# A change to a kernel

A Trainium2 kernel in raw Bass for eight cores. Each change is traced through the code before it is run; then its result is given, and at the end why.

## The inputs

From the reference program:

~~~python
kernel_name = 'mk_recurrent_d1_jaxref_1024_2796e7'
def setup_inputs(seed: int = 0):
    np.random.seed(seed)
    _w = jnp.asarray
    def _L0_attn_setup():
        import jax, jax.numpy as jnp
        import numpy as np
        PALACE_N = 64
        PALACE_BLOCK = 8
        def _palace_base():
            pid = jnp.arange(PALACE_N) // PALACE_BLOCK
            intra = pid[:, None] == pid[None, :]
            return jnp.where(intra, 1.0, 0.5).astype(jnp.float32)
        def _get_mask(T, inter_palace_weight):
            base = _palace_base()
            ii = jnp.arange(T) % PALACE_N
            base_T = base[ii[:, None], ii[None, :]]
            intra = (base_T == 1.0).astype(jnp.float32)
            inter = (base_T < 1.0).astype(jnp.float32)
            return intra + jax.nn.sigmoid(inter_palace_weight) * inter
        key = jax.random.key(seed)
        ks = jax.random.split(key, 5)
        B, T, D = (4, 2048, 1024)
        x = jax.random.normal(ks[0], (B, T, D), dtype=jnp.float32)
        s = 1.0 / np.sqrt(D)
        Wq = jax.random.normal(ks[1], (D, D), dtype=jnp.float32) * s
        Wk = jax.random.normal(ks[2], (D, D), dtype=jnp.float32) * s
        Wv = jax.random.normal(ks[3], (D, D), dtype=jnp.float32) * s
        inter_palace_weight = jnp.float32(0.1)
        return {'x': x, 'Wq': Wq, 'Wk': Wk, 'Wv': Wv, 'inter_palace_weight': inter_palace_weight}
    _L0_attn_in = _L0_attn_setup()
    def _L0_ffn_setup():
        import jax, jax.numpy as jnp
        import numpy as np
        EPS = 1e-05
        def _quantize(W):
            gamma = jnp.mean(jnp.abs(W))
            return jnp.clip(jnp.round(W / (gamma + EPS)), -1.0, 1.0)
        key = jax.random.key(seed)
        k_x, k_w1, k_b1, k_w2, k_b2 = jax.random.split(key, 5)
        n_embd = 1024
        d_ff = 4 * n_embd
        B, S = (4, 4096)
        bound1 = 1.0 / np.sqrt(n_embd)
        bound2 = 1.0 / np.sqrt(d_ff)
        x = jax.random.normal(k_x, (B, S, n_embd), dtype=jnp.float32)
        W1 = jax.random.uniform(k_w1, (d_ff, n_embd), jnp.float32, -bound1, bound1)
        b1 = jax.random.uniform(k_b1, (d_ff,), jnp.float32, -bound1, bound1)
        W2 = jax.random.uniform(k_w2, (n_embd, d_ff), jnp.float32, -bound2, bound2)
        b2 = jax.random.uniform(k_b2, (n_embd,), jnp.float32, -bound2, bound2)
        return {'x': x, 'W1': W1, 'b1': b1, 'W2': W2, 'b2': b2}
    _L0_ffn_in = _L0_ffn_setup()
    _d = {
        "L0_attn_x": _L0_attn_in["x"],
        "L0_attn_Wq": _L0_attn_in["Wq"],
        "L0_attn_Wk": _L0_attn_in["Wk"],
        "L0_attn_Wv": _L0_attn_in["Wv"],
        "L0_attn_inter_palace_weight": _L0_attn_in["inter_palace_weight"],
        "L0_ffn_W1": _L0_ffn_in["W1"],
        "L0_ffn_b1": _L0_ffn_in["b1"],
        "L0_ffn_W2": _L0_ffn_in["W2"],
        "L0_ffn_b2": _L0_ffn_in["b2"],
    }
    _x0 = _d["L0_attn_x"]
    _d["L0_attn_x"] = jax.random.normal(jax.random.fold_in(jax.random.key(seed), 1), (8, 2048, 1024), dtype=_x0.dtype)
    del _x0
    return _d
~~~

## The kernel

This version passes the check below.

~~~python
import contextlib
import numpy as np
import concourse.bass as bass
import concourse.mybir as mybir
from concourse.bass_utils import run_bass_kernel_spmd
F32 = mybir.dt.float32
BF16 = mybir.dt.bfloat16
AF = mybir.ActivationFunctionType
ALU = mybir.AluOpType
AX = mybir.AxisListType
T, D, F = 2048, 1024, 4096
H, HD = 16, 64
HP = H // 2
DC = D // 128
KC = T // 128
TS = T // 512
NQ = 4
FCQ = F // NQ // 128
NITP = HP * TS
NGR = NITP * KC // 2
NGAM = F * D // (128 * 2048)
ARENA = 209152
XR = 8
PR = 11
TR = 5
NRAW = 8
QR = 3
SR = 2
GR = 3
HR = 3
EARLY = 5
NWARM = 12
KX = 13
ER = 8
RR = 20
PRE = [("K", 0, 0), ("Q", 0), ("K", 0, 1), ("K", 0, 2)]
PRE_AT = dict(zip((7, 9, 11, 14), PRE))
FFN = []
for _q in range(NQ):
    FFN += [("F1", _q, fc, ts) for fc in range(FCQ) for ts in range(TS)]
    FFN += [("F2", _q, dc, ts) for dc in range(DC) for ts in range(TS)]
F_OF = {u: i for i, u in enumerate(FFN)}
THR_SLOT = (25, 65)
FFN_FROM = 29
NVIS = NGR // 4
def build_slots():
    slot = [None] * NGR
    for i in range(1, NITP):
        slot[8 * i - (6 if i <= 6 else 10)] = ("Q", i)
    for hp in range(1, HP):
        for ts, back in enumerate((17, 15, 12, 9)):
            assert slot[32 * hp - back] is None
            slot[32 * hp - back] = ("K", hp, ts)
    for k in range(2):
        assert slot[THR_SLOT[k]] is None
        slot[THR_SLOT[k]] = ("THR", k)
    free = [g for g in range(NGR) if slot[g] is None]
    vs = [("V0", KX), ("K", 0, TS - 1)] + [("V0", tc) for tc in range(KX + 1, KC)] + [("V", tc) for tc in range(KC)]
    fs = list(FFN)
    for g in free:
        if vs:
            slot[g] = vs.pop(0)
        elif g >= FFN_FROM:
            slot[g] = fs.pop(0)
    return slot, fs
SLOT, TAIL = build_slots()
UNITS = PRE + [u for u in SLOT if u is not None] + TAIL
NPRE = len(PRE)
NATT = len(UNITS) - len(TAIL)
U_OF = {u: i for i, u in enumerate(UNITS)}
LASTF2 = [("F2", NQ - 1, dc, ts) for dc in range(DC) for ts in range(TS)]
IN_PE = {u for n, u in enumerate(LASTF2) if n % 2 == 1 or n >= len(LASTF2) - 2}
def den_turn(v):
    return v < 2 * NRAW or (v % 2 == 0 and v // 2 > NRAW)
def plan_banks():
    bank, before = {}, {}
    for i, u in enumerate(PRE):
        bank[u], before[u] = 6 + i % 2, PRE[i - 2] if i >= 2 else None
    free = [(5, None), (bank[PRE[-2]], PRE[-2]), (bank[PRE[-1]], PRE[-1])]
    for g in range(NGR + 1):
        if g < NGR and SLOT[g] is not None:
            bank[SLOT[g]], before[SLOT[g]] = free.pop(0)
        if g >= 2 and SLOT[g - 2] is not None:
            free.append((bank[SLOT[g - 2]], SLOT[g - 2]))
        if g == NGR:
            free.append((bank[SLOT[g - 1]], SLOT[g - 1]))
        if g >= 4 and g % 4 == 0 and den_turn(g // 4 - 1):
            d = ("DEN", g // 4 - 1)
            bank[d], before[d] = free.pop(0)
            free.append((bank[d], d))
    d = ("DEN", NVIS)
    bank[d], before[d] = free.pop(0)
    free.append((bank[d], d))
    last = dict(free)
    for n, u in enumerate(TAIL):
        bank[u], before[u] = n % 8, TAIL[n - 8] if n >= 8 else last.get(n)
    return bank, before
BANK, BEFORE = plan_banks()
ON_ACT = {u for u in TAIL if u[0] == "F1"} | {u for u in PRE if u[0] == "K"} | IN_PE | {("Q", i) for i in range(NRAW + 2, NITP)}
EV_AT = {}
_n = [0, 0]
for _u in UNITS:
    _n[_u in ON_ACT] += 1
    EV_AT[_u] = _n[_u in ON_ACT]
NQZ = len(FFN) // 4
LOOP_OF = {SLOT[g]: g + 2 for g in range(NGR) if SLOT[g] is not None}
THR_EV = [LOOP_OF["THR", k] for k in range(2)]
def plan_quantising():
    at, full = {}, set()
    g = THR_EV[0]
    for n in range(NQZ):
        for part in range(2):
            if n == 8 and part == 0:
                g = max(g, THR_EV[1])
            if part == 1 and n >= QR:
                if FFN[4 * (n - QR) + 3] not in LOOP_OF:
                    return at, n
                g = max(g, LOOP_OF[FFN[4 * (n - QR) + 3]])
            if n > 0:
                while g in full or g % 8 == 6 or (g >= 8 * NRAW and g % 4 == 2):
                    g += 1
            if g > NGR:
                return at, n
            at.setdefault(g, []).append((n, part))
            full.add(g)
    return at, NQZ
QZ_AT, NQZ_ATT = plan_quantising()
def room(g):
    left = 56 if g >= 4 and g % 4 == 0 else 21
    if g >= 2 and SLOT[g - 2] is not None:
        left -= 14 if SLOT[g - 2][0] == "Q" else 7
    if g >= 8 and g % 8 == 0:
        left -= 18
    if g >= 8 and g % 8 == 6:
        left -= 10
    for n, part in QZ_AT.get(g, []):
        left -= 13 if part else 7
    return max(left, 0)
GAM_AT = {}
for _k, _from in enumerate((0, THR_SLOT[0] - 1)):
    _loops = range(_from, THR_SLOT[_k] - 1)
    _all, _sum, _i = sum(room(g) for g in _loops), 0, 0
    for _g in _loops:
        _sum += room(_g)
        while (_i + 1) * _all <= _sum * 2 * NGAM:
            GAM_AT.setdefault(_g, []).append(2 * NGAM * _k + _i)
            _i += 1
AHEAD = NQZ - 7
def quant_after(f):
    if f % 4 == 1 and NQZ_ATT <= f // 4 + 2 < AHEAD:
        return f // 4 + 2
    if f % 4 == 3 and 4 * (AHEAD - 8) <= f < 4 * (AHEAD - 1):
        return AHEAD + f // 4 - (AHEAD - 8)
    return None
QZ_ORDER = list(range(NQZ_ATT)) + [quant_after(F_OF[u]) for u in TAIL if quant_after(F_OF[u]) is not None]
assert sorted(QZ_ORDER) == list(range(NQZ))
QZ_POS = {n: i for i, n in enumerate(QZ_ORDER)}
STAGE = []
for _g in range(NGR + 2):
    STAGE += [("gam", i // 2) for i in GAM_AT.get(_g, []) if i % 2 == 0]
    STAGE += [("qz", n) for n, part in QZ_AT.get(_g, []) if part == 0 and n < NQZ_ATT]
for _u in TAIL:
    if quant_after(F_OF[_u]) is not None:
        STAGE.append(("qz", quant_after(F_OF[_u])))
assert len(STAGE) == 2 * NGAM + NQZ
assert all(LOOP_OF.get(FFN[4 * n], NGR + 9) > max(g for g, q in QZ_AT.items() if (n, 1) in q) for n in range(NQZ_ATT))
def perm_for(t):
    pid = (np.arange(t) % 64) // 8
    return np.argsort(pid, kind="stable")
def build_nc():
    nc = bass.Bass("TRN2", target_bir_lowering=False)
    xP = nc.dram_tensor("xP", [T, D], F32, kind="ExternalInput").ap()
    xT = nc.dram_tensor("xT", [D, T], F32, kind="ExternalInput").ap()
    wqd = nc.dram_tensor("wqb", [HP * 128, DC * 128], F32, kind="ExternalInput").ap()
    wkd = nc.dram_tensor("wkb", [HP * 128, DC * 128], F32, kind="ExternalInput").ap()
    wvd = nc.dram_tensor("wvb", [2 * 128, DC * 512], F32, kind="ExternalInput").ap()
    w1d = nc.dram_tensor("w1b", [F, D], F32, kind="ExternalInput").ap()
    w2d = nc.dram_tensor("w2b", [F, D], F32, kind="ExternalInput").ap()
    b1d = nc.dram_tensor("b1r", [128, F // 128], F32, kind="ExternalInput").ap()
    b2d = nc.dram_tensor("b2r", [128, DC], F32, kind="ExternalInput").ap()
    ipwd = nc.dram_tensor("ipw", [128, 1], F32, kind="ExternalInput").ap()
    idd = nc.dram_tensor("ident", [128, 128], BF16, kind="ExternalInput").ap()
    outT = nc.dram_tensor("outT", [D, T], F32, kind="ExternalOutput").ap()
    arena = nc.alloc_sbuf_tensor("arena", [128, ARENA], mybir.dt.uint8).ap()
    def at(off, cols, dtype):
        return arena[0:128, off:off + cols * (2 if dtype == BF16 else 4)].bitcast(dtype)
    vt = at(2 * T, HP * KC * 128, BF16)
    s_of = [at(2 * T * p, T, BF16) for p in range(HP)]
    o = 2 * T + 2 * HP * KC * 128
    o_xn = o
    xn = at(o, DC * T, BF16)
    o += 2 * DC * T
    o_att = o
    qb = [at(o + 2048 * i, 1024, BF16) for i in range(2)]
    o += 4096
    kb = [at(o + 2 * T * i, T, BF16) for i in range(2)]
    o += 4 * T
    pt = [at(o + 2048 * i, 1024, BF16) for i in range(PR)]
    o += 2048 * PR
    tt = [at(o + 2048 * i, 1024, BF16) for i in range(TR)]
    o += 2048 * TR
    dh = tt[0].bitcast(F32)
    wq = at(o, 1024, BF16)
    wk = at(o + 2048, 1024, BF16)
    o += 4096
    un = [at(o + 1024 * i, 512, BF16) for i in range(2)]
    lnd = at(o + 2048, 512, F32)
    rcp = at(o + 4096, 512, BF16)
    o += 5120
    o_xr = o_att + 2048 * (ER + 4)
    xr = [at(o_xr + 2048 * i if i < 4 else o_xn + 2048 * (i - 4), 512, F32) for i in range(RR)]
    sm = [at(o_xr + 2048 * (4 + i), 512, F32) for i in range(3)]
    wa = [at(o_xr + 2048 * (7 + i), 1024, BF16) for i in range(NQZ - AHEAD)]
    assert o_xr + 2048 * (7 + NQZ - AHEAD) <= o
    ot = [at(o_att + 2048 * i, 512, F32) for i in range(ER)]
    cb = [at(o_att + 2048 * (ER + i), 512, F32) for i in range(3)]
    gb = [at(o_att + 2048 * (ER + 3) + 1024 * i, 512, BF16) for i in range(2)]
    assert o_att + 2048 * (ER + 4) <= o
    o_y = o
    y = at(o, DC * T, BF16)
    o += 2 * DC * T
    o_h = o
    h = at(o, FCQ * T, BF16)
    o += 2 * FCQ * T
    gam = [at(o_y + (8192 * i + 16384) % 24576, 2048, F32) for i in range(GR)] + [at(o_h + 8192 * i, 2048, F32) for i in range(HR)]
    wv = [at(o_h + 24576, DC * 512, BF16), at(o_y + 8192 * GR, DC * 512, BF16)]
    xs = [at((o_h if i < 4 else o_y) + 4096 * (i % 4), 1024, F32) for i in range(XR)]
    xh = [at(o_h + 16384 + 2048 * i, 1024, BF16) for i in range(4)]
    stg = [at(o + 4096 * i, 1024, F32) for i in range(SR)]
    o += 4096 * SR
    wz = [at(o + 2048 * i, 1024, BF16) for i in range(QR)]
    o += 2048 * QR
    lt = at(o, 1024, BF16)
    o += 2048
    ident = at(o, 128, BF16)
    o += 256
    b1r = at(o, F // 128, F32)
    o += 128
    b2r = at(o, DC, F32)
    o += 32
    gred = at(o, 4 * NGAM, F32)
    o += 256
    gsum = [at(o + 32 * i, 1, F32) for i in range(2)]
    thr = [at(o + 64 + 32 * i, 1, F32) for i in range(2)]
    thrn = [at(o + 128 + 32 * i, 1, F32) for i in range(2)]
    o += 192
    onesf = at(o, 128, F32)
    o += 512
    ipwt, sge, sgp, sig, epsT = [at(o + 32 * i, 1, F32) for i in range(5)]
    o += 160
    bst = [at(o + 64 * i, 12, F32) for i in range(2)]
    o += 128
    bmv = [at(o + 32 * i, 2, F32) for i in range(4)]
    lnv = [at(o + 128 + 32 * i, 1, F32) for i in range(2)]
    rsd = [at(o + 192 + 32 * i, 1, F32) for i in range(4)]
    o += 320
    ones32 = at(o, 32, BF16)
    o += 64
    ltab = at(o, 1, F32)
    o += 32
    assert o <= ARENA, o
    PS = nc.alloc_psum_tensor("PS", [128, 4096], F32).ap()
    PSh = PS.bitcast(BF16)
    def bank(i):
        return PS[:, 512 * i:512 * (i + 1)]
    def gam_buffer(i):
        return (0, 3, 4, 1, 2, 5)[i % (GR + HR)] if i < NGAM else (i - NGAM) % GR
    GAM_IN = [[i for i in range(2 * NGAM) if gam_buffer(i) == r] for r in range(GR + HR)]
    def gam_turn(i):
        return GAM_IN[gam_buffer(i)].index(i)
    def turned(tc):
        b = 4 if tc == KC - 1 else tc % 2
        return PSh[:, 1024 * b:1024 * (b + 1)]
    def ternary(n):
        return wz[n % QR] if n < AHEAD else wa[n - AHEAD]
    def v_heads(half, kc):
        return vt.rearrange("p (h k c) -> p h k c", h=HP, k=KC)[:, 4 * half:4 * half + 4, kc, :]
    def t_at(g):
        return g - 8 * NRAW + 1
    def den_end(itp):
        return 8 * min(itp + 1, NRAW) + max(itp + 1 - NRAW, 0)
    def rcp_end(itp):
        return 2 * min(itp + 1, NRAW) + max(itp + 1 - NRAW, 0)
    def sums_in(g):
        return tt[(g // 4 % 3, 4, 3, 4)[g % 4]]
    es = contextlib.ExitStack()
    def sem(name):
        return es.enter_context(nc.semaphore(name))
    d_id, d_b1, d_b2, d_ipw = sem("d_id"), sem("d_b1"), sem("d_b2"), sem("d_ipw")
    d_x = [sem(f"d_x{i}") for i in range(XR)]
    d_w0 = [sem(f"d_w0{i}") for i in range(4)]
    d_wv1 = sem("d_wv1")
    d_wq, d_wk = sem("d_wq"), sem("d_wk")
    d_gam = [sem(f"d_gam{i}") for i in range(GR + HR)]
    d_stg = [sem(f"d_stg{i}") for i in range(SR)]
    d_xr = [sem(f"d_xr{i}") for i in range(RR)]
    d_out = [sem(f"d_out{i}") for i in range(ER)]
    p_tr, p_v, p_h, p_u = sem("p_tr"), sem("p_v"), sem("p_h"), sem("p_u")
    p_s, p_pv, p_d = sem("p_s"), sem("p_pv"), sem("p_d")
    a_sg, a_lnv, a_rs, a_xn, a_v = sem("a_sg"), sem("a_lnv"), sem("a_rs"), sem("a_xn"), sem("a_v")
    a_exp, a_ln, a_rc, a_u = sem("a_exp"), sem("a_ln"), sem("a_rc"), sem("a_u")
    a_n, a_dh = sem("a_n"), sem("a_dh")
    v_c, v_sg, v_st, v_mv, v_xh = sem("v_c"), sem("v_sg"), sem("v_st"), sem("v_mv"), sem("v_xh")
    v_u, v_s, v_t = sem("v_u"), sem("v_s"), sem("v_t")
    v_f, v_e, v_x, v_dc, v_d, v_rc = sem("v_f"), sem("v_e"), sem("v_x"), sem("v_dc"), sem("v_d"), sem("v_rc")
    v_gam, v_gs, v_thr, v_lt, v_qz = sem("v_gam"), sem("v_gs"), sem("v_thr"), sem("v_lt"), sem("v_qz")
    v_cb, v_o, a_si = sem("v_cb"), sem("v_o"), sem("a_si")
    def wait_out_of_psum(e, units):
        on_v = [EV_AT[u] for u in units if u not in ON_ACT]
        on_a = [EV_AT[u] for u in units if u in ON_ACT]
        if on_v:
            e.wait_ge(v_u, max(on_v))
        if on_a:
            e.wait_ge(a_u, max(on_a))
    def wait_bank(e, owner):
        if owner is None:
            return
        if owner[0] != "DEN":
            wait_out_of_psum(e, [owner])
        elif owner[1] >= 2 * NRAW:
            e.wait_ge(a_ln, owner[1] // 2)
        elif owner[1] % 2 == 0:
            e.wait_ge(a_dh, owner[1] // 2 + 1)
        else:
            e.wait_ge(v_dc, 2 * (owner[1] // 2) + 1)
    def sync_program(e):
        def weights_to_sum(i):
            src = (w1d if i < NGAM else w2d)[256 * (i % NGAM):256 * (i % NGAM + 1), :]
            r, turn = gam_buffer(i), gam_turn(i)
            if turn >= 1:
                e.wait_ge(v_gam, 2 * (GAM_IN[r][turn - 1] + 1))
            e.dma_start(out=gam[r][:], in_=src.rearrange("(b p) n -> p b n", p=128)).then_inc(d_gam[r], 16)
        for tc in range(KC):
            if tc == 2:
                e.wait_ge(d_w0[0], 16)
            elif tc == 3:
                e.wait_ge(d_w0[1], 16)
            if tc >= XR:
                e.wait_ge(v_xh, tc - XR + 1)
            e.dma_start(out=xs[tc % XR][:], in_=xP[tc * 128:(tc + 1) * 128, :]).then_inc(d_x[tc % XR], 16)
            if tc == 0:
                e.dma_start(out=ident[:], in_=idd[:]).then_inc(d_id, 16)
            if tc == XR + 1:
                e.dma_start(out=ipwt[:], in_=ipwd[:]).then_inc(d_ipw, 16)
        weights_to_sum(0)
        for i in range(1, EARLY):
            e.wait_ge(v_xh, 8 + 2 * i)
            weights_to_sum(i)
        e.wait_ge(p_tr, KC)
        weights_to_sum(EARLY)
        e.dma_start(out=b1r[:], in_=b1d[:]).then_inc(d_b1, 16)
        e.dma_start(out=b2r[:], in_=b2d[:]).then_inc(d_b2, 16)
        for kind, i in STAGE:
            if kind == "gam":
                if i > EARLY:
                    weights_to_sum(i)
            else:
                qi, j = i // 16, i % 16
                row = (qi * 8 + j % 8) * 128
                pos = QZ_POS[i]
                if pos >= SR:
                    e.wait_ge(v_qz, pos - SR + 1)
                e.dma_start(out=stg[pos % SR][:], in_=(w1d if j < 8 else w2d)[row:row + 128, :]
                            ).then_inc(d_stg[pos % SR], 16)
    def gpsimd_program(e):
        for i in range(4):
            e.dma_start(out=wv[0][:, 1024 * i:1024 * i + 1024], in_=wvd[0:128, 1024 * i:1024 * i + 1024]
                        ).then_inc(d_w0[i], 16)
        e.wait_ge(v_xh, 3)
        e.dma_start(out=wk[:], in_=wkd[0:128, :]).then_inc(d_wk, 16)
        e.wait_ge(v_xh, 5)
        e.dma_start(out=wq[:], in_=wqd[0:128, :]).then_inc(d_wq, 16)
        e.wait_ge(v_xh, 9)
        e.dma_start(out=wv[1][:], in_=wvd[128:256, :]).then_inc(d_wv1, 16)
        for hp in range(1, HP):
            e.wait_ge(p_u, U_OF[("K", hp - 1, TS - 1)] + 1)
            e.dma_start(out=wk[:], in_=wkd[hp * 128:(hp + 1) * 128, :]).then_inc(d_wk, 16)
            e.wait_ge(p_u, U_OF[("Q", hp * TS - 1)] + 1)
            e.dma_start(out=wq[:], in_=wqd[hp * 128:(hp + 1) * 128, :]).then_inc(d_wq, 16)
        e.wait_ge(v_s, NITP)
        for i, u in enumerate(LASTF2):
            dc, ts = u[2], u[3]
            if i == 4:
                e.wait_ge(p_u, U_OF[("F1", NQ - 1, FCQ - 1, TS - 1)] + 1)
            if i >= RR:
                e.wait_ge(v_o, i - RR + 1)
            e.dma_start(out=xr[i % RR][:], in_=xT[dc * 128:(dc + 1) * 128, ts * 512:(ts + 1) * 512]
                        ).then_inc(d_xr[i % RR], 16)
    def tensor_program(e):
        def begin(u):
            wait_bank(e, BEFORE[u])
            if u[0] == "V0":
                e.wait_ge(a_xn, u[1] + 1)
            elif u == ("K", 0, TS - 1):
                e.wait_ge(a_xn, KC)
            elif u[0] == "K" and u[2] == 0:
                e.wait_ge(d_wk, 16 * (u[1] + 1))
            elif u[0] == "Q" and u[1] % TS == 0:
                e.wait_ge(d_wq, 16 * (u[1] // TS + 1))
            elif u[0] == "V" and u[1] == 0:
                e.wait_ge(d_wv1, 16)
            elif u[0] == "THR":
                e.wait_ge(v_gs, u[1] + 1)
            elif u[0] == "F1" and u[3] == 0:
                e.wait_ge(v_qz, QZ_POS[F_OF[u] // 4] + 1)
            elif u[0] == "F2":
                qi, dc, ts = u[1], u[2], u[3]
                if ts == 0:
                    e.wait_ge(v_qz, QZ_POS[F_OF[u] // 4] + 1)
                if dc == 0:
                    wait_out_of_psum(e, [("F1", qi, fc, ts) for fc in range(FCQ)])
                if u in IN_PE:
                    wait_out_of_psum(e, [("F2", qi - 1, dc, ts)])
        def stationary(u, c):
            if u[0] in ("V0", "V"):
                return xn[:, c * T + u[1] * 128:c * T + (u[1] + 1) * 128]
            w = {"K": wk, "Q": wq}[u[0]] if u[0] in ("K", "Q") else ternary(F_OF[u] // 4)
            return w[:, c * 128:(c + 1) * 128]
        def moving(u, c):
            if u[0] in ("V0", "V"):
                return wv[u[0] == "V"][:, c * 512:(c + 1) * 512]
            ts = u[1] % TS if u[0] == "Q" else u[-1]
            return (h if u[0] == "F2" else xn)[:, c * T + ts * 512:c * T + (ts + 1) * 512]
        def unit(u):
            begin(u)
            out = bank(BANK[u])
            last = u in IN_PE
            if last:
                dc, ts = u[2], u[3]
                e.matmul(out, ident[:], y[:, dc * T + ts * 512:dc * T + (ts + 1) * 512],
                         start=True, stop=False)
            for c in range(8):
                mm = e.matmul(out, stationary(u, c), moving(u, c),
                              start=(c == 0 and not last), stop=(c == 7))
            mm.then_inc(p_u, 1)
        def row_half(u, hh, c):
            rows = slice(64 * hh, 64 * hh + 64)
            out = bank(BANK[u])
            if u[0] == "THR":
                if c == 7 * hh:
                    mm = e.matmul(out[:, 0:1], onesf[rows, :], gsum[u[1]][rows, :],
                                  start=(hh == 0), stop=(hh == 1), tile_position=(64 * hh, 0))
                    mm.then_inc(p_u if hh == 1 else p_h, 1)
                return
            mm = e.matmul(out, stationary(u, c)[rows, :], moving(u, c)[rows, :],
                          start=(hh == 0 and c == 0), stop=(hh == 1 and c == 7), tile_position=(64 * hh, 0))
            if hh == 0 and c == 7:
                mm.then_inc(p_h, 1)
            if hh == 1 and c == 7:
                mm.then_inc(p_u, 1)
        def slot(g, part):
            upper = SLOT[g] if g < NGR else None
            lower = SLOT[g - 1] if 1 <= g <= NGR else None
            older = SLOT[g - 2] if g >= 2 else None
            for i in range(4 * part, 4 * part + 4):
                if upper is not None:
                    if i == 0:
                        begin(upper)
                    row_half(upper, 0, i)
                if i == 0 and older is not None:
                    row_half(older, 1, 7)
                if i >= 1 and lower is not None:
                    if i == 1:
                        e.wait_ge(p_h, U_OF[lower] - NPRE + 1)
                    row_half(lower, 1, i - 1)
        def transposes(tc):
            e.wait_ge(v_xh, tc + 1)
            if tc >= 2:
                e.wait_ge(a_xn, tc - 1)
            for c in range(DC):
                mm = e.transpose(turned(tc)[:, 128 * c:128 * (c + 1)],
                                 xh[tc % 4][:, c * 128:(c + 1) * 128], ident[:])
            mm.then_inc(p_tr, 1)
        def keep_clock(n):
            for i in range(n):
                e.matmul(bank(4), tt[1][:, 0:128], tt[1][:, 512:1024], start=True, stop=True)
        def v_first(tc):
            e.wait_ge(a_xn, tc + 1)
            if tc >= 2:
                e.wait_ge(a_v, tc - 1)
            for c in range(DC):
                if tc == 0 and c % 2 == 0:
                    e.wait_ge(d_w0[c // 2], 16)
                mm = e.matmul(bank(2 + tc % 2), xn[:, c * T + tc * 128:c * T + (tc + 1) * 128],
                              wv[0][:, c * 512:(c + 1) * 512], start=(c == 0), stop=(c == DC - 1))
            mm.then_inc(p_v, 1)
        def scores(gi):
            itp, kc = gi // KC, gi % KC
            hp, qs, j = itp // TS, itp % TS, kc // 2
            if gi == 0:
                e.wait_ge(a_v, KX)
            if gi == 1:
                e.wait_ge(a_xn, KC - 1)
            if kc == 0:
                wait_out_of_psum(e, [("Q", itp)])
            if kc % 4 == 0 and qs == 0:
                wait_out_of_psum(e, [("K", hp, kc // 4)])
            if gi >= 2:
                e.wait_ge(a_exp, gi - 1)
            for hh in range(2):
                rows = slice(64 * hh, 64 * hh + 64)
                if j // 2 == qs:
                    rhs = qb[itp % 2].rearrange("p (b s c) -> p b s c", b=2, s=2)[rows, :, j % 2, :]
                else:
                    rhs = qb[itp % 2][rows, 256:768]
                mm = e.matmul(bank(2 - 2 * (kc % 2) + hh), kb[hp % 2][rows, kc * 128:(kc + 1) * 128], rhs,
                              start=True, stop=True, tile_position=(64 * hh, 0))
            mm.then_inc(p_s, 1)
        e.wait_ge(v_c, 4)
        e.wait_ge(d_id, 16)
        for tc in range(KC):
            if tc == KC - 1:
                scores(0)
            transposes(tc)
            if tc < 5:
                keep_clock(4 if tc else NWARM)
            if tc < 3:
                v_first(tc)
                keep_clock(4)
            if 4 <= tc <= KX:
                v_first(tc - 1)
            if tc in PRE_AT:
                unit(PRE_AT[tc])
        def pv(v, chunks):
            itp = v // 2
            hp = itp // TS
            for gi in chunks:
                kc = gi % KC
                if kc == 0 and itp >= 1:
                    e.wait_ge(a_n, itp)
                if gi == 0:
                    e.wait_ge(a_xn, KC)
                if gi == NGR:
                    wait_out_of_psum(e, [("V", tc) for tc in range(KC)])
                e.wait_ge(a_exp, gi + 1)
                if KX <= gi < KC:
                    wait_out_of_psum(e, [("V0", gi)])
                for q in range(4):
                    col = 128 * (hp * KC + kc) + 32 * q
                    mm = e.matmul(bank(4)[32 * q:32 * q + 32, :], vt[:, col:col + 32],
                                  pt[gi % PR][:, 512 * (q // 2):512 * (q // 2) + 512],
                                  start=(kc == 0), stop=(kc == KC - 1), tile_position=(0, 32 * q))
                mm.then_inc(p_pv, 1)
        def den(v):
            out = bank(BANK["DEN", v])
            wait_bank(e, BEFORE["DEN", v])
            if v < 2 * NRAW:
                for i in range(4):
                    for q in range(4):
                        mm = e.matmul(out[32 * q:32 * q + 32, :], ones32[:],
                                      pt[(8 * v + 2 * i + q // 2) % PR][:, 512 * (q % 2):512 * (q % 2) + 512],
                                      start=(i == 0), stop=(i == 3), tile_position=(0, 32 * q))
                    mm.then_inc(p_d, 1)
            else:
                e.wait_ge(v_x, v // 2 - NRAW)
                for q in range(4):
                    mm = e.matmul(out[32 * q:32 * q + 32, :], ones32[:],
                                  sums_in(4 * (v - 2))[:, 512 * (q // 2):512 * (q // 2) + 512],
                                  start=True, stop=True, tile_position=(0, 32 * q))
                mm.then_inc(p_d, 1)
        def visit(v):
            pv(v, range(8 * v, 8 * v + 4))
            if den_turn(v):
                den(v)
            pv(v, range(8 * v + 4, 8 * v + 8))
        for g in range(NGR):
            if g >= 1:
                scores(2 * g)
            if g >= 5 and g % 4 == 1:
                visit(g // 4 - 1)
            if g >= 1:
                slot(g - 1, 1)
            scores(2 * g + 1)
            slot(g, 0)
        slot(NGR - 1, 1)
        slot(NGR, 0)
        slot(NGR, 1)
        slot(NGR + 1, 0)
        visit(NVIS - 1)
        den(NVIS)
        for n, u in enumerate(TAIL):
            if n == 0:
                e.wait_ge(a_exp, NITP * KC)
            if n == 4:
                e.wait_ge(a_n, NITP)
            unit(u)
    def scalar_program(e):
        def to_xn(tc):
            e.wait_ge(p_tr, tc + 1)
            e.activation(out=xn.rearrange("p (c t) -> p c t", c=DC)[:, :, tc * 128:(tc + 1) * 128],
                         in_=turned(tc).rearrange("p (c t) -> p c t", c=DC),
                         func=AF.Copy).then_inc(a_xn, 1)
        def to_vt(tc):
            e.wait_ge(p_v, tc + 1)
            e.activation(out=v_heads(0, tc), in_=bank(2 + tc % 2).rearrange("p (h c) -> p h c", h=4),
                         func=AF.Copy).then_inc(a_v, 1)
        def exps(gi):
            b = 1024 - 1024 * (gi % 2)
            e.wait_ge(p_s, gi + 1)
            if gi >= PR:
                e.wait_ge(p_pv, gi - PR + 1)
                old = (gi - PR) // 2
                if old < 8 * NRAW:
                    e.wait_ge(p_d, old + 1)
                else:
                    e.wait_ge(v_t, t_at(old))
            e.activation(out=pt[gi % PR][:], in_=PS[:, b:b + 1024], func=AF.Exp,
                         scale=0.125, bias=-4.0).then_inc(a_exp, 1)
        e.wait_ge(v_c, 1)
        e.activation(out=ltab[:], in_=epsT[:], func=AF.Ln)
        def inverse_deviation(tc):
            e.wait_ge(v_mv, tc + 1)
            e.activation(out=lnv[tc % 2][:], in_=bmv[tc % 4][:, 1:2], func=AF.Ln,
                         bias=epsT[:, 0:1]).then_inc(a_lnv, 1)
            e.wait_ge(a_lnv, tc + 1)
            if tc >= 4:
                e.wait_ge(v_xh, tc - 3)
            e.activation(out=rsd[tc % 4][:], in_=lnv[tc % 2][:], func=AF.Exp, scale=-0.5).then_inc(a_rs, 1)
        def keys(u):
            e.wait_ge(p_u, U_OF[u] + 1)
            e.activation(out=kb[0][:, 512 * u[2]:512 * u[2] + 512], in_=bank(BANK[u]), func=AF.Copy).then_inc(a_u, 1)
        for tc in range(3):
            inverse_deviation(tc)
            to_xn(tc)
        to_vt(0)
        inverse_deviation(3)
        for tc in range(3, KC):
            if tc + 1 < KC:
                inverse_deviation(tc + 1)
            if tc >= 4:
                to_xn(tc - 1)
            if tc < KX + 2:
                to_vt(tc - 2)
            if tc == XR:
                e.wait_ge(d_ipw, 16)
                e.activation(out=sge[:], in_=ipwt[:], func=AF.Exp, scale=-1.0).then_inc(a_sg, 1)
            if tc - 1 in PRE_AT and PRE_AT[tc - 1][0] == "K":
                keys(PRE_AT[tc - 1])
        exps(0)
        to_xn(KC - 1)
        def ln_den(itp):
            if itp < NRAW:
                e.wait_ge(v_d, itp + 1)
                e.activation(out=lnd[0:64, :], in_=lnd[0:64, :], func=AF.Ln).then_inc(a_ln, 1)
            else:
                e.wait_ge(p_d, den_end(itp))
                e.wait_ge(a_rc, rcp_end(itp - 1))
                e.activation(out=lnd[:], in_=bank(BANK["DEN", 2 * itp + 2]), func=AF.Ln).then_inc(a_ln, 1)
        def recip(itp):
            e.wait_ge(a_ln, itp + 1)
            if itp >= 1:
                e.wait_ge(v_s, itp)
            if itp < NRAW:
                for hh in range(2):
                    e.activation(out=rcp[64 * hh:64 * hh + 32, :], in_=lnd[32 * hh:32 * hh + 32, :], func=AF.Exp,
                                 scale=-1.0).then_inc(a_rc, 1)
            else:
                e.activation(out=rcp[:], in_=lnd[:], func=AF.Exp, scale=-1.0).then_inc(a_rc, 1)
        def queries(itp):
            src = bank(BANK["Q", itp])
            e.wait_ge(p_u, U_OF["Q", itp] + 1)
            e.wait_ge(p_s, (itp - 1) * KC)
            e.activation(out=qb[itp % 2][:, 256:768], in_=src, func=AF.Copy, scale=sig[:, 0:1])
            e.activation(out=qb[itp % 2].rearrange("p (a c) -> p a c", a=4)[:, 0:4:3, :],
                         in_=src.rearrange("p (a c) -> p a c", a=2), func=AF.Copy).then_inc(a_u, 1)
        def numerators(itp):
            e.wait_ge(p_pv, (itp + 1) * KC)
            if itp >= 2:
                e.wait_ge(v_s, itp - 1)
            e.activation(out=un[itp % 2][:], in_=bank(4), func=AF.Copy).then_inc(a_n, 1)
        def first_half_den(itp):
            e.wait_ge(p_d, 8 * itp + 4)
            if itp >= 1:
                e.wait_ge(v_d, itp)
            e.activation(out=dh[:], in_=bank(BANK["DEN", 2 * itp]), func=AF.Copy).then_inc(a_dh, 1)
        for gi in range(2 * NGR):
            if gi >= 1:
                exps(gi)
            if gi % 16 == 2 and gi >= 16:
                if NRAW + 2 <= gi // 16 + 1 < NITP:
                    queries(gi // 16 + 1)
                numerators(gi // 16 - 1)
            if gi % 16 == 10 and gi >= 16:
                ln_den(gi // 16 - 1)
            if gi % 16 == 10 and gi // 16 < NRAW:
                first_half_den(gi // 16)
            if gi % 16 == 10 and gi >= 16:
                recip(gi // 16 - 1)
        numerators(NITP - 1)
        ln_den(NITP - 1)
        recip(NITP - 1)
        def send(n):
            dc, ts = LASTF2[n][2], LASTF2[n][3]
            e.wait_ge(v_o, n + 1)
            e.dma_start(out=outT[dc * 128:(dc + 1) * 128, ts * 512:(ts + 1) * 512],
                        in_=ot[n % ER][:]).then_inc(d_out[n % ER], 16)
        e.wait_ge(d_b1, 16)
        for u in TAIL:
            if u[0] == "F1":
                qi, fc, ts = u[1], u[2], u[3]
                e.wait_ge(p_u, U_OF[u] + 1)
                e.activation(out=h[:, fc * T + ts * 512:fc * T + (ts + 1) * 512], in_=bank(BANK[u]),
                             func=AF.Relu, bias=b1r[:, qi * FCQ + fc:qi * FCQ + fc + 1]).then_inc(a_u, 1)
            elif u in LASTF2:
                n = LASTF2.index(u)
                if u in IN_PE:
                    e.wait_ge(p_u, U_OF[u] + 1)
                else:
                    e.wait_ge(v_u, EV_AT[u])
                if n >= 2:
                    e.wait_ge(v_cb, n - 1)
                else:
                    e.wait_ge(v_s, NITP)
                e.activation(out=gb[n % 2][:], in_=bank(BANK[u]) if u in IN_PE else sm[n // 2 % 3],
                             func=AF.Silu).then_inc(a_u if u in IN_PE else a_si, 1)
                if n >= 3:
                    send(n - 3)
        for n in range(len(LASTF2) - 3, len(LASTF2)):
            send(n)
        for i in range(ER):
            e.wait_ge(d_out[i], 16 * (len(LASTF2) // ER))
    def vector_program(e):
        e.memset(epsT[:], 1e-5).then_inc(v_c, 1)
        e.memset(ones32[:], 1.0).then_inc(v_c, 1)
        e.memset(onesf[:], 1.0).then_inc(v_c, 1)
        e.memset(tt[1][:], 0.0).then_inc(v_c, 1)
        def stats(tc):
            e.wait_ge(d_x[tc % XR], 16 * (tc // XR + 1))
            for i in range(2):
                e.bn_stats(out=bst[tc % 2][:, 6 * i:6 * i + 6],
                           in_=xs[tc % XR][:, 512 * i:512 * i + 512]).then_inc(v_st, 1)
            e.wait_ge(v_st, 2 * tc + 2)
            if tc >= 4:
                e.wait_ge(a_lnv, tc - 3)
                e.wait_ge(v_xh, tc - 3)
            e.bn_aggr(out=bmv[tc % 4][:], in_=bst[tc % 2][:]).then_inc(v_mv, 1)
        def normalise(tc):
            e.wait_ge(a_rs, tc + 1)
            e.wait_ge(v_mv, tc + 1)
            if tc >= 4:
                e.wait_ge(p_tr, tc - 3)
            e.tensor_scalar(out=xh[tc % 4][:], in0=xs[tc % XR][:], scalar1=bmv[tc % 4][:, 0:1],
                            scalar2=rsd[tc % 4][:, 0:1], op0=ALU.subtract, op1=ALU.mult).then_inc(v_xh, 1)
        def out_of_psum(u):
            i = U_OF[u]
            src = bank(BANK[u])
            e.wait_ge(p_u, i + 1)
            if u[0] == "K":
                hp, ts = u[1], u[2]
                if hp >= 2:
                    e.wait_ge(p_s, (hp - 1) * TS * KC)
                e.tensor_copy(out=kb[hp % 2][:, ts * 512:(ts + 1) * 512], in_=src).then_inc(v_u, 1)
            elif u[0] == "Q":
                itp = u[1]
                if itp == 0:
                    e.wait_ge(v_sg, 2)
                if itp >= 2:
                    e.wait_ge(p_s, (itp - 1) * KC)
                e.tensor_single_scalar(out=qb[itp % 2][:, 256:768], in_=src, scalar=sig[:, 0:1], op=ALU.mult)
                e.tensor_copy(out=qb[itp % 2].rearrange("p (a c) -> p a c", a=4)[:, 0:4:3, :],
                              in_=src.rearrange("p (a c) -> p a c", a=2)).then_inc(v_u, 1)
            elif u[0] in ("V0", "V"):
                e.tensor_copy(out=v_heads(u[0] == "V", u[1]), in_=src.rearrange("p (h c) -> p h c", h=4)).then_inc(v_u, 1)
            elif u[0] == "THR":
                k = u[1]
                e.tensor_scalar(out=thr[k][:], in0=src[:, 0:1], scalar1=0.5 / (D * F), scalar2=0.5e-5,
                                op0=ALU.mult, op1=ALU.add).then_inc(v_u, 1)
                e.wait_ge(v_u, EV_AT[u])
                e.tensor_single_scalar(out=thrn[k][:], in_=thr[k][:], scalar=-1.0, op=ALU.mult).then_inc(v_thr, 1)
            elif u[0] == "F1":
                qi, fc, ts = u[1], u[2], u[3]
                if F_OF[u] == 0:
                    e.wait_ge(d_b1, 16)
                e.tensor_scalar(out=h[:, fc * T + ts * 512:fc * T + (ts + 1) * 512], in0=src,
                                scalar1=b1r[:, qi * FCQ + fc:qi * FCQ + fc + 1], scalar2=0.0,
                                op0=ALU.add, op1=ALU.max).then_inc(v_u, 1)
            else:
                qi, dc, ts = u[1], u[2], u[3]
                yt = y[:, dc * T + ts * 512:dc * T + (ts + 1) * 512]
                if qi == 0:
                    if (dc, ts) == (0, 0):
                        e.wait_ge(d_b2, 16)
                    e.tensor_single_scalar(out=yt, in_=src, scalar=b2r[:, dc:dc + 1], op=ALU.add).then_inc(v_u, 1)
                elif qi == NQ - 1:
                    n = LASTF2.index(u)
                    e.wait_ge(v_u, EV_AT[("F2", qi - 1, dc, ts)])
                    e.wait_ge(v_s, NITP)
                    if n >= 6:
                        e.wait_ge(a_si, n // 2 - 2)
                    e.tensor_tensor(out=sm[n // 2 % 3][:], in0=yt, in1=src, op=ALU.add).then_inc(v_u, 1)
                else:
                    e.wait_ge(v_u, EV_AT[("F2", qi - 1, dc, ts)])
                    e.tensor_tensor(out=yt, in0=yt, in1=src, op=ALU.add).then_inc(v_u, 1)
        def absolute_sum(i):
            blk, k = i // 2, i // (2 * NGAM)
            r = gam_buffer(blk)
            e.wait_ge(d_gam[r], 16 * (gam_turn(blk) + 1))
            e.tensor_reduce(out=gred[:, i:i + 1], in_=gam[r][:, 1024 * (i % 2):1024 * (i % 2) + 1024],
                            axis=AX.X, op=ALU.add, apply_absolute_value=True).then_inc(v_gam, 1)
            if i % (2 * NGAM) == 2 * NGAM - 1:
                e.wait_ge(v_gam, i + 1)
                e.tensor_reduce(out=gsum[k][:], in_=gred[:, 2 * k * NGAM:2 * (k + 1) * NGAM], axis=AX.X,
                                op=ALU.add).then_inc(v_gs, 1)
        def below(n):
            k = n // 8 % 2
            e.wait_ge(v_thr, k + 1)
            pos = QZ_POS[n]
            e.wait_ge(d_stg[pos % SR], 16 * (pos // SR + 1))
            if pos >= 1:
                e.wait_ge(v_qz, pos)
            e.tensor_single_scalar(out=lt[:], in_=stg[pos % SR][:], scalar=thrn[k][:, 0:1],
                                   op=ALU.is_lt).then_inc(v_lt, 1)
        def quantised(n):
            k = n // 8 % 2
            pos = QZ_POS[n]
            e.wait_ge(v_lt, pos + 1)
            if n >= AHEAD:
                e.wait_ge(v_s, NITP)
            elif n >= QR:
                e.wait_ge(p_u, U_OF[FFN[4 * (n - QR) + 3]] + 1)
            e.scalar_tensor_tensor(out=ternary(n)[:], in0=stg[pos % SR][:], scalar=thr[k][:, 0:1], in1=lt[:],
                                   op0=ALU.is_gt, op1=ALU.subtract).then_inc(v_qz, 1)
        def tile_sum(g):
            s = g - 8 * NRAW
            e.wait_ge(a_exp, 2 * g + 2)
            if g % 4 == 0 and s >= 12:
                if g // 4 % 2 == 1:
                    e.wait_ge(p_d, den_end((g // 4 - 3) // 2))
                else:
                    e.wait_ge(v_x, (g // 4 - 3) // 2 - NRAW + 1)
            if g % 4 == 2 and s >= 4:
                e.wait_ge(v_e, s // 4)
            if g % 2 == 1 and s >= 2:
                e.wait_ge(v_f, s // 2)
            e.tensor_tensor(out=sums_in(g)[:], in0=pt[(2 * g) % PR][:], in1=pt[(2 * g + 1) % PR][:],
                            op=ALU.add).then_inc(v_t, 1)
        def four_sum(g):
            e.wait_ge(v_t, t_at(g + 1))
            e.tensor_tensor(out=sums_in(g)[:], in0=sums_in(g)[:], in1=sums_in(g + 1)[:],
                            op=ALU.add).then_inc(v_f, 1)
        def eight_sum(g):
            e.wait_ge(v_f, (g - 8 * NRAW) // 2 + 2)
            e.tensor_tensor(out=sums_in(g)[:], in0=sums_in(g)[:], in1=sums_in(g + 2)[:],
                            op=ALU.add).then_inc(v_e, 1)
        def sixteen_sum(itp):
            e.wait_ge(v_e, 2 * (itp - NRAW) + 2)
            e.tensor_tensor(out=sums_in(8 * itp)[:], in0=sums_in(8 * itp)[:], in1=sums_in(8 * itp + 4)[:],
                            op=ALU.add).then_inc(v_x, 1)
        def denominators(itp):
            e.wait_ge(p_d, den_end(itp))
            e.wait_ge(a_dh, itp + 1)
            e.tensor_tensor(out=dh[:], in0=dh[:], in1=bank(BANK["DEN", 2 * itp + 1]), op=ALU.add).then_inc(v_dc, 1)
            e.wait_ge(v_dc, 2 * itp + 1)
            if itp >= 1:
                e.wait_ge(a_rc, 2 * itp)
            e.tensor_copy(out=lnd[0:64, :], in_=dh[64:128, :]).then_inc(v_dc, 1)
            e.wait_ge(v_dc, 2 * itp + 2)
            e.tensor_tensor(out=lnd[0:64, :], in0=lnd[0:64, :], in1=dh[0:64, :], op=ALU.add).then_inc(v_d, 1)
        def attended(itp):
            hp, qs = itp // TS, itp % TS
            e.wait_ge(a_rc, rcp_end(itp))
            if itp < NRAW:
                for hh in range(2):
                    e.tensor_copy(out=rcp[64 * hh + 32:64 * hh + 64, :],
                                  in_=rcp[64 * hh:64 * hh + 32, :]).then_inc(v_rc, 1)
                e.wait_ge(v_rc, 2 * itp + 2)
            e.wait_ge(a_n, itp + 1)
            e.tensor_tensor(out=s_of[hp][:, qs * 512:(qs + 1) * 512], in0=un[itp % 2][:],
                            in1=rcp[:], op=ALU.mult).then_inc(v_s, 1)
        def product(n):
            dc, ts = LASTF2[n][2], LASTF2[n][3]
            if LASTF2[n] in IN_PE:
                e.wait_ge(a_u, EV_AT[LASTF2[n]])
            else:
                e.wait_ge(a_si, n // 2 + 1)
            if n == 0:
                e.wait_ge(v_s, NITP)
            if n >= 3:
                e.wait_ge(v_o, n - 2)
            e.tensor_tensor(out=cb[n % 3][:], in0=gb[n % 2][:], in1=s_of[dc][:, ts * 512:(ts + 1) * 512],
                            op=ALU.mult).then_inc(v_cb, 1)
        def result(n):
            e.wait_ge(d_xr[n % RR], 16 * (n // RR + 1))
            if n >= ER:
                e.wait_ge(d_out[n % ER], 16 * (n // ER))
            e.wait_ge(v_cb, n + 1)
            e.tensor_tensor(out=ot[n % ER][:], in0=cb[n % 3][:], in1=xr[n % RR][:], op=ALU.add).then_inc(v_o, 1)
        stats(0)
        for tc in range(KC):
            if 4 <= tc + 1 < KC:
                stats(tc + 1)
            normalise(tc)
            if tc < 3:
                stats(tc + 1)
            if tc == XR + 1:
                e.wait_ge(a_sg, 1)
                e.tensor_single_scalar(out=sgp[:], in_=sge[:], scalar=1.0, op=ALU.add).then_inc(v_sg, 1)
                e.wait_ge(v_sg, 1)
                e.reciprocal(out=sig[:], in_=sgp[:]).then_inc(v_sg, 1)
            if tc - 2 in PRE_AT and PRE_AT[tc - 2][0] == "Q":
                out_of_psum(PRE_AT[tc - 2])
        for g in range(NGR + 2):
            done = SLOT[g - 2] if g >= 2 else None
            sums = 8 * NRAW < g <= NGR
            if sums:
                tile_sum(g - 1)
            if done is not None and done not in ON_ACT:
                out_of_psum(done)
            if sums and g % 2 == 0:
                four_sum(g - 2)
            if sums and g % 4 == 0:
                eight_sum(g - 4)
            if g > 8 * NRAW + 1 and g % 8 == 1:
                sixteen_sum(g // 8 - 1)
            for n, i in enumerate(GAM_AT.get(g, [])):
                if n == 2 and 8 <= g <= 8 * NRAW and g % 8 == 0:
                    denominators(g // 8 - 1)
                absolute_sum(i)
            if 8 <= g <= 8 * NRAW and g % 8 == 0 and len(GAM_AT.get(g, [])) <= 2:
                denominators(g // 8 - 1)
            if g >= 8 and g % 8 == 6:
                attended(g // 8 - 1)
            for n, part in QZ_AT.get(g, []):
                if n < NQZ_ATT:
                    (quantised if part else below)(n)
        for n, u in enumerate(TAIL):
            if n == 4:
                attended(NITP - 1)
            if u not in ON_ACT:
                out_of_psum(u)
            if u in LASTF2:
                n = LASTF2.index(u)
                if n >= 1:
                    product(n - 1)
                if n >= 2:
                    result(n - 2)
            if quant_after(F_OF[u]) is not None:
                below(quant_after(F_OF[u]))
                quantised(quant_after(F_OF[u]))
        result(len(LASTF2) - 2)
        product(len(LASTF2) - 1)
        result(len(LASTF2) - 1)
    with nc.Block() as block:
        block.tensor(tensor_program)
        block.scalar(scalar_program)
        block.vector(vector_program)
        block.sync(sync_program)
        block.gpsimd(gpsimd_program)
    es.close()
    return nc
def _blocks(wT, rows, cols):
    k, n = wT.shape[0] // rows, wT.shape[1] // cols
    return np.ascontiguousarray(wT.reshape(k, rows, n, cols).transpose(2, 1, 0, 3)).reshape(n * rows, k * cols)
def _prep_inputs(x, Wq, Wk, Wv, ipw, W1, b1, W2, b2):
    import ml_dtypes
    perm = perm_for(T)
    wqb = _blocks(np.asarray(Wq, dtype=np.float32).T, 128, 128)
    wkb = _blocks(np.asarray(Wk, dtype=np.float32).T, 128, 128)
    wvb = _blocks(np.asarray(Wv, dtype=np.float32).T, 128, 512)
    w1b = _blocks(np.asarray(W1, dtype=np.float32).T, 128, 128)
    w2T = np.asarray(W2, dtype=np.float32).T
    w2b = np.concatenate([_blocks(w2T[q * (F // NQ):(q + 1) * (F // NQ)], 128, 128) for q in range(NQ)])
    b1r = np.ascontiguousarray(np.asarray(b1, dtype=np.float32).reshape(F // 128, 128).T)
    b2r = np.ascontiguousarray(np.asarray(b2, dtype=np.float32).reshape(D // 128, 128).T)
    ipw_ = np.full((128, 1), np.asarray(ipw, dtype=np.float32).reshape(()), dtype=np.float32)
    ident = np.eye(128, dtype=ml_dtypes.bfloat16)
    x = np.asarray(x, dtype=np.float32)
    in_maps = []
    for c in range(x.shape[0]):
        xP = np.ascontiguousarray(x[c][perm])
        in_maps.append({"xP": xP, "xT": np.ascontiguousarray(xP.T), "wqb": wqb, "wkb": wkb, "wvb": wvb,
                        "w1b": w1b, "w2b": w2b, "b1r": b1r, "b2r": b2r, "ipw": ipw_, "ident": ident})
    return in_maps, perm
def kernel(L0_attn_x, L0_attn_Wq, L0_attn_Wk, L0_attn_Wv, L0_attn_inter_palace_weight,
           L0_ffn_W1, L0_ffn_b1, L0_ffn_W2, L0_ffn_b2):
    in_maps, perm = _prep_inputs(L0_attn_x, L0_attn_Wq, L0_attn_Wk, L0_attn_Wv,
                                 L0_attn_inter_palace_weight, L0_ffn_W1, L0_ffn_b1,
                                 L0_ffn_W2, L0_ffn_b2)
    nc = build_nc()
    B = len(in_maps)
    res = run_bass_kernel_spmd(nc, in_maps, core_ids=list(range(B)))
    out = np.empty((B, T, D), dtype=np.float32)
    for c in range(B):
        out[c][perm] = np.asarray(res.results[c]["outT"]).T
    return out
~~~

## The check

Each version is built for the chip and then run in the instruction-level simulator with its race detector on. The run must end, and the outputs must be finite and agree with the reference within bounds. A version can fail by a data race, a semaphore race, a deadlock, NaN or inf, wrong values, a read of memory that it has not written, or a refusal by the build. The simulator fills memory that was never written with NaN and refuses most reads of bytes that still belong to an earlier tile. The race detector takes semaphore waits and drains, with what follows from them, as order. Queue order serves between TensorE's matmuls and transposes, except in the row-tile case below; on another engine it does not order a compute instruction's write after an earlier compute instruction's read, whatever the distance. It also counts as data races, when nothing orders them, two engines on one PSUM bank and 32-partition quadrant, reads included; two matmuls from different row tiles of one tiling mode into one bank and quadrant; and two Pool instructions in which different Q7 cores both read or both write the same 16 partitions, the cores being counted from each operand's start partition. A wait on an engine's compute instruction covers its earlier compute instructions. Most reads of SBUF or PSUM bytes last written under another tensor's name are refused, padding included.

## Change 1, to the kernel above

~~~diff
--- before.py
+++ after.py
@@ -424,6 +424,17 @@
         def unit(u):
             begin(u)
             out = bank(BANK[u])
+            if u == LASTF2[-1]:
+                dc, ts = u[2], u[3]
+                for half in range(2):
+                    cols = slice(256 * half, 256 * half + 256)
+                    e.matmul(out[:, cols], ident[:], y[:, dc * T + ts * 512:dc * T + (ts + 1) * 512][:, cols],
+                             start=True, stop=False)
+                    for c in range(8):
+                        mm = e.matmul(out[:, cols], stationary(u, c), moving(u, c)[:, cols],
+                                      start=False, stop=(c == 7))
+                    mm.then_inc(p_u, 1)
+                return
             last = u in IN_PE
             if last:
                 dc, ts = u[2], u[3]
@@ -577,8 +588,9 @@
         slot(NGR, 1)
         slot(NGR + 1, 0)
         visit(NVIS - 1)
-        den(NVIS)
         for n, u in enumerate(TAIL):
+            if n == 2:
+                den(NVIS)
             if n == 0:
                 e.wait_ge(a_exp, NITP * KC)
             if n == 4:
@@ -703,6 +715,14 @@
                              func=AF.Relu, bias=b1r[:, qi * FCQ + fc:qi * FCQ + fc + 1]).then_inc(a_u, 1)
             elif u in LASTF2:
                 n = LASTF2.index(u)
+                if u == LASTF2[-1]:
+                    e.wait_ge(v_cb, n - 1)
+                    for half in range(2):
+                        cols = slice(256 * half, 256 * half + 256)
+                        e.wait_ge(p_u, U_OF[u] + 1 + half)
+                        e.activation(out=gb[n % 2][:, cols], in_=bank(BANK[u])[:, cols],
+                                     func=AF.Silu).then_inc(a_u, 1)
+                    continue
                 if u in IN_PE:
                     e.wait_ge(p_u, U_OF[u] + 1)
                 else:
@@ -715,10 +735,17 @@
                              func=AF.Silu).then_inc(a_u if u in IN_PE else a_si, 1)
                 if n >= 3:
                     send(n - 3)
-        for n in range(len(LASTF2) - 3, len(LASTF2)):
+        for n in range(len(LASTF2) - 4, len(LASTF2) - 1):
             send(n)
+        for half in range(2):
+            cols = slice(256 * half, 256 * half + 256)
+            n = len(LASTF2) - 1
+            dc, ts = LASTF2[n][2], LASTF2[n][3]
+            e.wait_ge(v_o, n + 1 + half)
+            e.dma_start(out=outT[dc * 128:(dc + 1) * 128, ts * 512:(ts + 1) * 512][:, cols],
+                        in_=ot[n % ER][:, cols]).then_inc(d_out[n % ER], 16)
         for i in range(ER):
-            e.wait_ge(d_out[i], 16 * (len(LASTF2) // ER))
+            e.wait_ge(d_out[i], 16 * (len(LASTF2) // ER + (i == (len(LASTF2) - 1) % ER)))
     def vector_program(e):
         e.memset(epsT[:], 1e-5).then_inc(v_c, 1)
         e.memset(ones32[:], 1.0).then_inc(v_c, 1)
@@ -938,8 +965,19 @@
                 below(quant_after(F_OF[u]))
                 quantised(quant_after(F_OF[u]))
         result(len(LASTF2) - 2)
-        product(len(LASTF2) - 1)
-        result(len(LASTF2) - 1)
+        n = len(LASTF2) - 1
+        dc, ts = LASTF2[n][2], LASTF2[n][3]
+        e.wait_ge(d_xr[n % RR], 16 * (n // RR + 1))
+        e.wait_ge(d_out[n % ER], 16 * (n // ER))
+        e.wait_ge(v_o, n - 2)
+        for half in range(2):
+            cols = slice(256 * half, 256 * half + 256)
+            e.wait_ge(a_u, EV_AT[LASTF2[n]] + half)
+            e.tensor_tensor(out=cb[n % 3][:, cols], in0=gb[n % 2][:, cols],
+                            in1=s_of[dc][:, ts * 512:(ts + 1) * 512][:, cols], op=ALU.mult).then_inc(v_cb, 1)
+            e.wait_ge(v_cb, n + 1 + half)
+            e.tensor_tensor(out=ot[n % ER][:, cols], in0=cb[n % 3][:, cols], in1=xr[n % RR][:, cols],
+                            op=ALU.add).then_inc(v_o, 1)
     with nc.Block() as block:
         block.tensor(tensor_program)
         block.scalar(scalar_program)
~~~

### Trace

**Step 1. The hunks.**
- `unit`: for `LASTF2[-1]`, two passes over column halves of one bank, each with an identity matmul and eight more, and a `p_u` increment per half.
- Tail loop on the PE: `den(NVIS)` moves from before `TAIL[0]` to just before `TAIL[2]`. It touches `p_d` and one DEN bank.
- ScalarE tail: the last unit gets two Silu activations into halves of `gb[1]`, two `a_u` increments, and a `continue`.
- ScalarE sends: range shifted by one, the last tile sent in two half DMAs, and the final `d_out` wait raised for one slot.
- VectorE end: the last product and result are split by halves, with waits on `a_u`, `v_cb`, `v_o`, `d_xr` and `d_out`.

**Step 2. Sizes.** NITP = 8·4 = 32, NGR = 32·16/2 = 256, NVIS = 64. FFN holds 4·(32+32) = 256 units. Slots taken by Q, K and THR: 31 + 28 + 2 = 61, leaving 195 free. `vs` has 1+1+2+16 = 20 entries, which fill the 20 free slots below 29. So 175 FFN units sit in slots and the tail starts at `FFN[175]`. Since 175 = 128 + 32 + 15, `TAIL[0]` is ("F2", 2, 3, 3) and `TAIL[1]` is ("F2", 2, 4, 0).

**Step 3. Can the moved `den(64)` deadlock?** ScalarE runs `numerators(31)`, then `ln_den(31)`, which waits `p_d` ≥ `den_end(31)` = 64 + 24 = 88. Only `den(64)` supplies the last one. The PE must therefore get through `TAIL[0]` and `TAIL[1]` without ScalarE passing that point.
- `TAIL[0]` waits `a_exp` ≥ 512, issued before `numerators(31)`.
- `TAIL[1]` has ts = 0 and waits `v_qz` for ternary 176//4 = 44. `quant_after` first yields n at f = 177, giving 46, and the assert on `QZ_ORDER` then makes NQZ_ATT 46. Number 44 is thus quantised in VectorE's attention loop. That loop contains no `attended(31)`, which comes at tail n = 4.
- Neither unit has dc = 0, and neither is in `IN_PE`.

The PE reaches `den(64)`. That waits `v_x` ≥ 32 − 8 = 24, set by `sixteen_sum(31)` at g = 257, which does not need the tail. No cycle.

**Step 4. Does `den(64)` collide over its bank or its input?** `free` only ever holds banks 5, 6 and 7, while `TAIL[0]` and `TAIL[1]` write banks 0 and 1. Whichever tail unit among n = 5..7 takes DEN's bank finds `last` = ("DEN", 64) and waits `a_ln` ≥ 32. The operand is `sums_in(248)` = `tt[2]`. The later writer of that region (`wa[0]`) waits for `v_s` ≥ 32, which descends from `p_d` through `a_ln`, `a_rc` and `attended(31)`. PE tail n = 4 waits `a_n` ≥ 32, from `numerators(31)`, which does not need DEN. This move is ordered throughout.

**Step 5. The split accumulation: are the sums right?** The last unit is n = 31, ("F2", 3, 7, 3), with `last` behaviour kept by the identity matmul over `y`. Half 0 writes `out[:, 0:256]`: start on the identity, then c = 0..7 accumulate. Half 1 starts with `start=True` on columns 256:512 of the same bank. The Trainium skill's page on PSUM says such a start clears written-bits over the whole bank and touched quadrants, but not the data. Half 0 has no further matmul, so its values survive. All shapes are 128×256 fp32, half a bank. Arithmetic is sound.

**Step 6. Who reads half 0, and when?** The question is whether ScalarE reads the bank while the PE still writes it.
- PE: after c = 7 of half 0, `mm.then_inc(p_u, 1)` makes `p_u` = U+1, with U = `U_OF[u]`. The next instruction is the half 1 identity matmul into `out[:, 256:512]`. Nothing lies between them, and `begin(u)` runs only once, ahead of both halves.
- ScalarE: with half = 0, `e.wait_ge(p_u, U_OF[u] + 1 + half)` passes at U+1. The activation then reads `bank(BANK[u])[:, 0:256]`.

So the ScalarE read of half 0 is ordered after the half 0 matmuls only. The nine half 1 matmuls are on the PE with no wait for `a_u`, and the read has no wait for U+2. The columns are disjoint, but both cover all 128 partitions, so the bank and all four quadrants are shared. The Trainium skill's PSUM page states that a TensorE write and a ScalarE read on one bank and quadrant collide even at disjoint columns, returning wrong data on the chip. The check counts exactly that pair as a data race.

Might another earlier wait order them? ScalarE's `v_cb` ≥ 30 concerns products 28 and 29, and says nothing of half 1. Before half 1 the PE's only waits are those in `begin(u)`, all before half 0. The pair stays unordered.

**Step 7. The second half on ScalarE.** It waits `p_u` ≥ U+2, after every matmul of the unit, so that read is clean. `gb[1]` was last read by `product(29)`, covered by `v_cb` ≥ 30.

**Step 8. VectorE's tail.** `a_u` waits are EV_AT and EV_AT + 1; this is the last ScalarE unit, so the two increments are E and E+1. `cb[31 % 3]` = `cb[1]` was last read by `result(28)`, covered by `v_o` ≥ 29. `v_cb` goes 32, 33, matching `n + 1 + half`. `ot[7]` waits `d_out[7]` ≥ 48, the three sends n = 7, 15, 23. `xr[31 % 20]` = `xr[11]` waits `d_xr[11]` ≥ 32. Each half's add waits on its own product. Clean.

**Step 9. Sends.** The `continue` skips `send(28)`. The loop after it runs 28, 29, 30. The last two DMAs wait `v_o` ≥ 32 and 33; `result(30)` leaves 31. `d_out[7]` totals 48 + 32 = 80, equal to 16·(4+1); the others total 64. Two DMAs share `d_out[7]`, but the only later wait takes the full total.

**Step 10. Weighing.** The moved DEN, counters, buffers and sums hold together, and no deadlock appears. One fault remains: the ScalarE read of half 0 against the PE's half 1 writes in one bank. It is present on every schedule, as no wait separates the two, and half 1 is queued directly behind half 0. The forecast is a refusal by the race detector for a PSUM bank conflict.

Verdict before the run: it fails with a data race (chance of passing: 3 in 100).

### Result

The version failed with a data race.

~~~text
PsumBankConflict: PSUM bank conflict (core 0): Activation READ(PS) and the earlier PE WRITE(PS) both use PSUM bank 0, partitions 0-31, and nothing orders them: the earlier instruction is PE instruction #8470 and engine Activation is only synchronized with PE instructions through #8461.
Prior Instruction I-10474 :  PE Matmult out=[dt.float32@PS_set+256:[[4096, 128], [1, 256]]] in=[dt.bfloat16@arena_set+94464:[[104576, 128], [1, 256]], dt.bfloat16@arena_set+61312:[[104576, 128], [1, 128]]] start_tensor_calc=False stop_tensor_calc=True tile_size=(128, 128) tile_position=(0, 0)  update:S[p_u]++1
Current Instruction I-13259 : ACT Activation out=[dt.bfloat16@arena_set+46592:[[104576, 128], [1, 256]]] in=[dt.float32@PS_set:[[4096, 128], [1, 256]], 0, 1, 0] func=ActivationFunctionType.Silu  update:S[a_u]++1
~~~

## Trying a fix

Step 6 found this fault. The Silu on columns 0:256 knows PE through #8461, half 0's last matmul; #8470, half 1's ninth, also uses bank 0. Half 1 needs another bank: bank 1, once its last owner `TAIL[-8]` is out. Waiting for both halves would undo the split.

~~~diff
--- before.py
+++ after.py
@@ -429,4 +429,7 @@
                 for half in range(2):
                     cols = slice(256 * half, 256 * half + 256)
+                    if half == 1:
+                        wait_bank(e, TAIL[-8])
+                    out = bank(BANK[u] + half)
                     e.matmul(out[:, cols], ident[:], y[:, dc * T + ts * 512:dc * T + (ts + 1) * 512][:, cols],
                              start=True, stop=False)
@@ -721,5 +724,5 @@
                         cols = slice(256 * half, 256 * half + 256)
                         e.wait_ge(p_u, U_OF[u] + 1 + half)
-                        e.activation(out=gb[n % 2][:, cols], in_=bank(BANK[u])[:, cols],
+                        e.activation(out=gb[n % 2][:, cols], in_=bank(BANK[u] + half)[:, cols],
                                      func=AF.Silu).then_inc(a_u, 1)
                     continue
~~~

`TAIL` has 81 units, so the last owns bank 0 and `TAIL[-8]`, index 73, is the last owner of bank 1. That is `LASTF2[24]`, read out by VectorE alone, and the added `v_u` wait covers its read. VectorE reaches that add without needing the last unit, so no cycle forms. Silu on bank 0 then meets PE writes in bank 1 only. The counts stay as they were. What remains is a fault in the split result or sends that the first report hid. Chance of passing: 93 in 100.

The patched version passed the check.

The run confirms the two edits together, on this check only and not on a chip. The patch cures the fault: ScalarE drains half 0 from one bank while TensorE fills another, and every part of the change stays. The one added wait is on VectorE's read of `LASTF2[24]`, seven units before the last. A PE wait for the first `a_u` of the split, placed before half 1, would also order the pair but give up that overlap.

## Why change 1 failed

The deciding rule is in the check and on the Trainium skill's PSUM page: a TensorE write and a ScalarE read of one bank and 32-partition quadrant conflict when nothing orders them, disjoint columns included. Before the change the unit's only `p_u` increment sat on its last matmul, so the Silu followed all of them. The page measured `PSUM_COLLISION` and mostly wrong data for colliding readers, so a chip would be harmed whenever the two overlap.

The trace in hindsight. Step 6 decided it, with the right pair and the right count of nine matmuls.

Step 3 is thin in one place: the assert alone gives `NQZ_ATT` at least 46. The planner stops at 46 because `FFN[175]` is not in `LOOP_OF`. Ternary 44 is safe either way.

The patched version keeps the moved `den(NVIS)`, the split sends and the new counts, so the check found nothing against the findings of steps 3, 4, 8 and 9.

To carry over. When a PSUM result is split into column halves so that another engine can drain the first while TensorE fills the second, check that the halves lie in different banks, and that the second bank's previous reader is waited for.
